# A change to a kernel

A Trainium2 kernel in raw Bass for eight cores. Each change is traced through the code before it is run; then its result is given, and at the end why.

## The inputs

From the reference program:

~~~python
kernel_name = 'mk_prb_d1_jaxref_2048_d8fb3e'
~~~

The reference program's inputs, by name, type and shape, before any split over the cores:

~~~text
L0_attn_q: float32 [4, 4096, 2048]
L0_attn_W_q: float32 [2048, 2048]
L0_attn_W_k: float32 [2048, 2048]
L0_attn_W_v: float32 [2048, 2048]
L0_attn_W_o: float32 [2048, 2048]
L0_ffn_w1: float32 [8192, 2048]
L0_ffn_b1: float32 [8192]
L0_ffn_ln_g: float32 [8192]
L0_ffn_ln_b: float32 [8192]
L0_ffn_w2: float32 [2048, 8192]
L0_ffn_b2: float32 [2048]
~~~

## The kernel

This version passes the check below. Parts that the changes do not touch are left out, as marked.

~~~python
import math
from contextlib import ExitStack
import numpy as np
import concourse.bass as bass
import concourse.mybir as mybir
from concourse.bass_utils import run_bass_kernel_spmd
F32 = mybir.dt.float32
BF16 = mybir.dt.bfloat16
FP8 = mybir.dt.float8e4
U8 = mybir.dt.uint8
AF = mybir.ActivationFunctionType
ALU = mybir.AluOpType
AX = mybir.AxisListType
MAGIC = 12582912.0
NEGBIG = -1.0e9
EPS = 1e-5
D = 2048
KV = 4096
OWN = 2048
INNER = 8192
DC = 16
NT = 32
NO = 16
SCALE = 1.0 / math.sqrt(D)
PE, DVE, ACT, POOL, SP = "pe", "dve", "act", "pool", "sp"
ENGS = (PE, DVE, ACT, POOL, SP)
class Prog:
    def __init__(self):
        self.nc = bass.Bass("TRN2", target_bir_lowering=False)
        self.q = {e: [] for e in ENGS}
        self.sems = {}
        self.cnt = {}
        self.passed = {e: {} for e in ENGS}
        self.phase = "0"
        self.dma_open = {}
        self.nbar = 0
    def sem(self, name):
        if name not in self.sems:
            self.sems[name] = self.nc.alloc_semaphore(name=name)
            self.cnt[name] = 0
        return self.sems[name]
    def bump(self, name, k):
        self.sem(name)
        self.cnt[name] += k
        return (name, self.cnt[name])
    def wait(self, eng, *toks):
        need = {}
        for t in toks:
            if t is not None and t[1] > need.get(t[0], 0):
                need[t[0]] = t[1]
        for name, v in need.items():
            if self.passed[eng].get(name, 0) < v:
                self.passed[eng][name] = v
                s = self.sem(name)
                self.q[eng].append(lambda e, s=s, v=v: e.wait_ge(s, v))
    def put(self, eng, fn, waits, sig=True):
        self.wait(eng, *waits)
        if not sig:
            self.q[eng].append(fn)
            return None
        tok = self.bump(f"{eng}_{self.phase}", 1)
        s = self.sems[tok[0]]
        self.q[eng].append(lambda e: fn(e).then_inc(s, 1))
        return tok
    def flush(self):
        todo = self.q
        self.q = {e: [] for e in ENGS}
        def run(items):
            def body(eng):
                for fn in items:
                    fn(eng)
            return body
# ... lines 73 to 77 left out
    def barrier(self, keep=()):
        for name, v in list(self.dma_open.items()):
            if name not in keep:
                self.wait(SP, (name, v))
                del self.dma_open[name]
        self.nbar += 1
        s, v = self.sem("bar"), 5 * self.nbar
        def stop(e):
            e.drain()
            e.nop().then_inc(s, 1)
            e.wait_ge(s, v)
        for eng in ENGS:
            self.q[eng].append(stop)
        self.flush()
    def dma(self, eng, slot, out, in_, *waits):
        self.wait(eng, *waits)
        tok = self.bump(slot, 16)
        self.dma_open[slot] = tok[1]
        s = self.sems[slot]
        self.q[eng].append(lambda e: e.dma_start(out=out, in_=in_).then_inc(s, 16))
        return tok
    def mm(self, out, lhsT, rhs, start, stop, *waits, sig=False):
        return self.put(PE, lambda e: e.matmul(out, lhsT, rhs, start=start, stop=stop), waits, sig)
    def tr(self, out, in_, ident, *waits, sig=False):
        return self.put(PE, lambda e: e.transpose(out, in_, ident), waits, sig)
    def act(self, out, in_, func, *waits, scale=1.0, bias=0.0, acc=None):
        return self.put(ACT, lambda e: e.activation(out, in_, func, bias=bias, scale=scale,
                                                    accum_out=acc), waits)
    def sgn8(self, out, in_, bias, *waits):
        return self.put(ACT, lambda e: e.activation(out, in_, AF.Sign, bias=bias, saturate=False),
                        waits)
    def acp(self, out, in_, *waits):
        return self.put(ACT, lambda e: e.copy(out, in_), waits)
    def vcp(self, out, in_, *waits):
        return self.put(DVE, lambda e: e.tensor_copy(out, in_), waits)
    def ts(self, out, in_, s1, s2, o1, o2, *waits):
        return self.put(DVE, lambda e: e.tensor_scalar(out, in_, s1, s2, o1, o2), waits)
    def ts1(self, out, in_, s1, o1, *waits):
        return self.put(DVE, lambda e: e.tensor_scalar(out, in_, s1, None, o1), waits)
    def tt(self, out, a, b, op, *waits):
        return self.put(DVE, lambda e: e.tensor_tensor(out, a, b, op), waits)
    def stt(self, out, a, s, b, o1, o2, *waits):
        return self.put(DVE, lambda e: e.scalar_tensor_tensor(out, a, s, b, o1, o2), waits)
    def red(self, out, in_, op, *waits, absv=False, neg=False):
        return self.put(DVE, lambda e: e.tensor_reduce(out, in_, axis=AX.X, op=op, negate=neg,
                                                       apply_absolute_value=absv), waits)
    def gtt(self, out, a, b, op, *waits):
        return self.put(POOL, lambda e: e.tensor_tensor(out, a, b, op), waits)
    def rcp(self, out, in_, *waits):
        return self.put(DVE, lambda e: e.reciprocal(out, in_), waits)
KB = 1024
R1, R2, R3, R4, BG, END = 0, 64 * KB, 136 * KB, 168 * KB, 186 * KB, 204 * KB
class Build(Prog):
    def declare(self):
        nc = self.nc
        def din(name, shape):
            return nc.dram_tensor(name, shape, F32, kind="ExternalInput").ap()
        def scr(name, shape, dt):
            return nc.dram_tensor(name, shape, dt, kind="Internal").ap()
# ... lines 137 to 146 left out
        self.b2_in = din("b2_in", [128, D])
# ... lines 148 to 150 left out
        self.y = nc.dram_tensor("y", [OWN, D], F32, kind="ExternalOutput").ap()
# ... lines 152 to 155 left out
        self.wq_scr = [scr("w1q_scr", [32, 128, 4096], FP8), scr("w2q_scr", [32, 128, 4096], FP8)]
        self.base_scr = scr("base_scr", [NO, 128, D], F32)
    def at(self, name, cols, dt, off):
        return self.nc.alloc_sbuf_tensor_at(name, [128, cols], dt, offset=self.org + off).ap()
    def banks(self, st, names, dts=None):
        out = []
        for n in names:
            dt = BF16 if n.startswith("T") else F32
            out.append(st.enter_context(self.nc.psum_tensor(n, [128, 1024 if dt == BF16 else 512],
                                                            dt)).ap())
        return out
    def init(self, st):
        nc = self.nc
        self.org = (nc.sbuf_base + 31) // 32 * 32
        off = [0]
        def const(name, cols, dt):
            size = cols * (2 if dt == BF16 else 4)
            t = self.at(name, cols, dt, off[0])
            off[0] += (size + 31) // 32 * 32
            return t
        self.ident = const("ident", 128, BF16)
        self.mask = const("mask", 256, F32)
        self.onesf = const("onesf", 128, F32)
# ... lines 179 to 185 left out
        self.RS = const("RS", 32, F32)
        self.NB = const("NB", 32, F32)
        self.QS = const("QS", 16, F32)
        self.BST = [const(f"BST{i}", 24, F32) for i in range(2)]
        self.DQ = const("DQ", 16, F32)
        self.D2 = const("D2", 16, F32)
        self.HS = [const(f"HS{i}", 32, F32) for i in range(2)]
        assert off[0] <= 3904
        self.org += 3904
        assert self.org + END <= nc.sbuf_usable_end
        self.WS = [self.at(f"WS{i}", 1024, F32, BG + 4 * KB * i) for i in range(4)]
        self.WS += [self.at(f"WS{4 + i}", 1024, F32, R4 + o * KB) for i, o in enumerate((8, 12, 4, 8))]
        self.O8 = [self.at(f"O8_{i}", 2048, FP8, o) for i, o in enumerate((BG + 16 * KB, R4 + 2 * KB))]
        identf = self.at("identf", 128, F32, R4)
        a = self.dma(SP, "i0", identf, self.ident_in)
        b = self.dma(SP, "i1", self.mask, self.mask_in)
        self.phase = "k"
        self.put(DVE, lambda e: e.memset(self.eps, EPS), ())
        self.put(DVE, lambda e: e.memset(self.nmag, -MAGIC), ())
        self.put(DVE, lambda e: e.memset(self.onesf, 1.0), ())
        self.c_tok = self.vcp(self.ident, identf, a, b)
        for eng in (ACT, PE, SP):
            self.wait(eng, self.c_tok)
    def tick(self, rate):
        self.due += rate
        while self.due >= 1.0:
            self.due -= 1.0
            if self.bg_n < self.bg_max:
                next(self.bg, None)
    def mean(self, wi):
        m = self.wm[wi]
        t = self.red(m[:, 3:4], self.absacc, ALU.add, self.stat_tok)
        t = self.mm(self.mean_ps[:, 0:1], self.onesf, m[:, 3:4], True, True, t, *self.mean_w, sig=True)
        t = self.ts(m[:, 0:1], self.mean_ps[:, 0:1], 1.0 / (D * INNER), 1e-5, ALU.mult, ALU.max, t)
        self.mean_rd = t
        self.mean_tok = self.rcp(m[:, 1:2], m[:, 0:1], t)
    def background(self):
        units = [(k, wi, u) for wi in range(2) for k in "sq" for u in range(128)]
        src = (self.w1_in, self.w2_in)
        ld, d, sto, in_buf = {}, {}, {}, {}
        self.loaded = 0
        ENG = {ACT: "a", POOL: "p", SP: "s"}
        self.wq_tok = [[[] for _ in range(32)] for _ in range(2)]
        self.bg_end = []
        def refill():
            while self.spare and self.loaded < len(units):
                n = self.loaded
                self.loaded += 1
                b, toks = self.spare.pop(0)
                _, wi, u = units[n]
                in_buf[n] = b
                ld[n] = self.dma(self.bg_eng, f"wl{ENG[self.bg_eng]}{b}", self.WS[b],
                                 src[wi][u // 2][:, (u % 2) * 1024:(u % 2 + 1) * 1024], *toks)
        def release(n, t):
            b = in_buf[n]
            if b in self.retire:
                self.retire.remove(b)
                self.retired[b] = t
            else:
                self.spare.append((b, (t,)))
            refill()
        def sign(n):
            _, wi, u = units[n]
            b = u // 2 % 2
            t = self.sgn8(self.O8[b][:, u % 2 * 1024:(u % 2 + 1) * 1024], self.WS[in_buf[n]], self.nmag,
                          d[n], sto.get(b), *self.o8_w)
            self.o8_w = ()
            release(n, t)
            if u % 2:
                sto[b] = self.dma(self.bg_eng, f"wst{ENG[self.bg_eng]}{b}",
                                  self.wq_scr[wi][u // 4][:, b * 2048:(b + 1) * 2048].bitcast(U8),
                                  self.O8[b].bitcast(U8), t)
                self.wq_tok[wi][u // 4].append(sto[b])
            self.bg_end = [t, *sto.values()]
        refill()
        yield
        for n, (kind, wi, u) in enumerate(units):
            if kind == "s":
                if u == 0 and n:
                    sign(n - 1)
                w = self.WS[in_buf[n]]
                t = self.act(w, w, AF.Abs, ld[n], acc=self.absacc[:, u:u + 1])
                release(n, t)
                self.stat_tok = t
            else:
                if u == 0:
                    self.mean(wi)
                w = self.WS[in_buf[n]]
                d[n] = self.ts(w, w, self.wm[wi][:, 1:2], MAGIC, ALU.mult, ALU.add, ld[n],
                               self.mean_tok)
                if u:
                    sign(n - 1)
            self.bg_n = n + 1
            yield
        sign(len(units) - 1)
    def phase_kq(self):
        st = ExitStack()
        W = [self.at(f"WKQ{j}", 4096, BF16, R2 + 8 * KB * j) for j in range(8)]
        T1 = [self.at("RT1a", 1024, F32, R2 + 64 * KB), self.at("RT1b", 1024, F32, R1 + 56 * KB)]
        T2 = [self.at("RT2a", 1024, F32, R2 + 68 * KB), self.at("RT2b", 1024, F32, R1 + 60 * KB)]
        XT = [self.at(f"XT{i}", 8192, BF16, R3 + 16 * KB * i) for i in range(2)]
        XA = [self.at(f"XA{i}", D, F32, R1 + 8 * KB * i) for i in range(4)]
        XN = [self.at(f"XN{i}", D, BF16, R1 + (32 + 4 * i) * KB) for i in range(3)]
        XQ = self.at("XQ", D, BF16, R1 + 44 * KB)
        XQT = [self.at(f"XQT{i}", D, BF16, R1 + (48 + 4 * i) * KB) for i in range(2)]
        TR = [self.at(f"TR{i}", 1024, F32, R4 + 4 * KB * i) for i in range(3)]
        KO = [self.at(f"KO{i}", 1024, BF16, R4 + (12 + 2 * i) * KB) for i in range(3)]
        self.QT = [self.at(f"QT{g}", 8192, BF16, R1 + 16 * KB * g) for g in range(4)]
        KP = [st.enter_context(self.nc.psum_tensor(f"KP{i}", [128, 1024], F32)).ap()
              for i in range(3)]
        TP = self.banks(st, ["TP0", "TP1"])
        MV, SD, RS, NB, QS = self.MV, self.SD, self.RS, self.NB, self.QS
# ... lines 298 to 302 left out
        pair_t, rope_mul, rope_t, ko_st, tr_ld, w_ld, xo_ld = {}, {}, {}, {}, {}, {}, {}
        own = lambda t: t % 2 == 0
        def load(t):
            if t < NT:
                xa_ld[t] = self.dma(SP, f"xa{t % 4}", XA[t % 4], self.x_in[t], xa_free.get(t - 4))
        def step_a(t):
            x = XA[t % 4]
            bst = self.BST[t % 2]
            for c in range(4):
                s = self.put(DVE, lambda e, c=c: e.bn_stats(bst[:, 6 * c:6 * c + 6],
                                                            x[:, 512 * c:512 * c + 512]),
                             (xa_ld[t],) if c == 0 else ())
            aggr[t] = self.put(DVE, lambda e: e.bn_aggr(MV[:, 2 * t:2 * t + 2], bst), (s,))
            rs_t[t] = self.act(SD[:, t:t + 1], MV[:, 2 * t + 1:2 * t + 2], AF.Sqrt, aggr[t],
                               bias=self.eps)
# ... lines 318 to 333 left out
        def step_c(t):
            i = t // 2
            x, q = XA[t % 4], QS[:, 8 * (i % 2):8 * (i % 2) + 8]
            a = self.red(q[:, 2:3], x, ALU.max, t32[t], absv=True)
            r = self.rcp(q[:, 3:4], SD[:, t:t + 1], r2_t[t])
            m = self.ts(self.amax[:, i:i + 1], q[:, 2:3], q[:, 3:4], 1e-5, ALU.mult, ALU.max, a, r)
            v = self.rcp(q[:, 4:5], self.amax[:, i:i + 1], m)
            s = self.ts(q[:, 5:6], q[:, 4:5], q[:, 3:4], 127.0, ALU.mult, ALU.mult, v)
            z = self.ts(x, x, q[:, 5:6], MAGIC, ALU.mult, ALU.add, s, xn_t[t])
            xq_t[t] = self.act(XQ, x, AF.Identity, z, xq_pe[0], bias=self.nmag)
            xa_free[t] = xq_t[t]
            load(t + 4)
        def transposes(src, dst, ready, *w):
            for h in range(2):
                for d in range(8):
                    pe = self.tr(TP[h][:, d * 128:(d + 1) * 128],
                                 src[:, (h * 8 + d) * 128:(h * 8 + d + 1) * 128], self.ident,
                                 ready, tp_free[h], sig=(d == 7))
                tp_free[h] = self.acp(dst[:, h * 1024:(h + 1) * 1024], TP[h], pe, *w)
            return pe, tp_free[1]
        def step_p(t):
            b = t // 4
            dst = XT[b % 2][:, (t % 4) * 2048:(t % 4 + 1) * 2048]
            xn_pe[t], xt_t[t] = transposes(XN[t % 3], dst, xn_t[t], pair_t.get(8 * (b - 2) + 7),
                                           xo_st.get(t - 8))
            if own(t):
                xo_st[t] = self.dma(SP, f"xos{t // 2 % 4}", self.xo_scr[t // 2], dst, xt_t[t])
        def step_q(t):
            i = t // 2
            xq_pe[0], ev = transposes(XQ, XQT[i % 2], xq_t[t], xqt_st.get(i - 2))
            xqt_st[i] = self.dma(SP, f"xqs{i % 2}", self.xq_scr[i], XQT[i % 2], ev)
        def trig(s):
            if s < 96:
                tr_ld[s] = self.dma(SP, f"tr{s % 3}", TR[s % 3], self.tr_in[s], rope_mul.get(s - 3))
        def xo_load(g):
            b = 8 + g
            for z in range(4):
                i = 4 * g + z
                t = 2 * i
                xo_ld[b, z] = self.dma(SP, f"xol{b % 2}{z}", XT[b % 2][:, z * 2048:(z + 1) * 2048],
                                       self.xo_scr[i], xo_st[t], pair_t[8 * (b - 2) + 7],
                                       *(xo_st[4 * (b - 2) + y] for y in (0, 2) if b < 10))
# ... lines 376 to 388 left out
        def rope(s):
# ... lines 390 to 407 left out
            else:
                qo = self.QT[b - 8][:, j * 1024:(j + 1) * 1024]
                gone = ()
                if s == 64:
                    gone = (rope_t[63], xn_pe[31], xq_pe[0], xn_t[31], xq_t[30], xn_st[29], xn_st[30],
                            xn_st[31], xqt_st[14], xqt_st[15])
                self.tt(qo[:, 0:512], t1[:, 0:512], t2[:, 512:1024], ALU.subtract, a, m, *gone)
                rope_t[s] = self.tt(qo[:, 512:1024], t2[:, 0:512], t1[:, 512:1024], ALU.add)
            trig(s + 3)
        for t in range(4):
            load(t)
        for j in range(8):
            w_ld[j, False] = self.dma(POOL, f"wkq{j}", W[j], self.wk_in[j],
                                      xa_ld[3] if j > 1 else None)
        for s in range(3):
            trig(s)
        plan = {}
        for t in range(NT):
            s0 = 2 * t - 11
            plan.setdefault(s0, []).append((step_a, t))
            plan.setdefault(s0 + 1, []).append((step_b, t))
            plan.setdefault(s0 + 2, []).append((step_p, t))
            if own(t):
                plan.setdefault(s0 + 2, []).append((step_c, t))
                plan.setdefault(s0 + 3, []).append((step_q, t))
        for s in range(min(plan), 96):
            if s >= 0:
                pair(s)
            for fn, t in plan.get(s, ()):
                fn(t)
            if s >= 0:
                if s >= 55 and s % 8 == 7 and s // 8 < 10:
                    xo_load(s // 8 - 6)
                rope(s)
            if s == 3:
                next(self.bg)
            elif s > 3:
                self.tick(1.1 if s < 64 else 2.0)
        while self.bg_n < 128:
            next(self.bg)
        self.pair_t, self.rope_t, self.ko_st, self.xn_st, self.xqt_st = pair_t, rope_t, ko_st, xn_st, xqt_st
        e = [rope_mul[93], rope_mul[94], rope_mul[95]]
        self.bank = [e[0], e[0], e[1], e[1], e[2], e[2], tp_free[0], tp_free[1]]
        self.o8_w = (e[0],)
        for b in (4, 5):
            self.spare.append((b, (e[2], ko_st[61], ko_st[62], ko_st[63])))
        st.close()
    def pieces(self):
        order = [("x", 0, q) for q in range(8)]
        order += [("x", e, q) for e in (1, 2, 3) for q in (6, 7, 5, 4, 3, 2, 1, 0)]
        order += [("v", v, 0) for v in range(16)]
        order += [("o", e, q) for e in range(4) for q in range(4)]
        self.order = order[::-1]
        self.U = [self.at(f"U{i}", 2048, BF16, R3 + 4 * KB * i) for i in range(8)]
        self.u_at, self.u_ld = {}, {}
        self.left = {}
    def fetch(self, slot, *waits):
        if not self.order:
            return
        kind, e, q = self.order[-1]
        if kind == "o" and slot > 5:
            self.left[slot] = waits
            return
        p = self.order.pop()
        dst = self.U[slot]
        if kind != "x":
            src = self.wv_in[e] if kind == "v" else self.wo_in[4 * e + q]
            tok = self.dma(POOL, f"uw{slot}", dst, src, *waits)
        else:
            src = self.xn_scr[4 * q:4 * q + 4, :, e * 512:(e + 1) * 512].rearrange("k p c -> p k c")
            dst = dst.rearrange("p (k c) -> p k c", k=4)
            tok = self.dma(SP, f"u{slot}", dst, src, *waits, *(self.xn_st[4 * q + z] for z in range(4)))
        self.u_at[p], self.u_ld[p] = slot, tok
    def phase_att(self):
        self.phase = "a"
        st = ExitStack()
        B = self.banks(st, [f"AT{i}" for i in range(8)])
        bank = self.bank
        QT = self.QT
        KBL = [self.at(f"KB{i}", 8192, BF16, R3 + 16 * KB * i) for i in range(2)]
        po = [0, 6 * KB, 20 * KB, 42 * KB]
        P = [self.at(f"P{g}", (8 * g + 6) * 512, BF16, R2 + po[g]) for g in range(4)]
        NBM, LB, CC = [self.at(n, 128, F32, R4 + 4 * KB + 512 * k)
                       for k, n in enumerate(("NBM", "LB", "CC"))]
        SS = self.at("SS", 64, F32, R4 + 4 * KB + 1536)
        DT = [self.at(f"DT{i}", 128, BF16, R4 + 6 * KB + 256 * i) for i in range(4)]
        self.AXT = self.at("AXT", 16 * 2048, BF16, R1)
        AXT = self.AXT
        s_bank, p_bank = (6, 7, 0, 1), (2, 3)
        kb_ld, kb_pe, exp_t, rc_t, dt_pe, pt_ev = {}, {}, {}, {}, {}, {}
        nS, ndt, nev = [0], [0], [0]
        todo, due = [], []
        self.mean_ps, self.mean_w, self.bg_max, self.bg_eng = B[2], [bank[2]], 512, POOL
        def kload(n):
            deps = [self.ko_st[8 * n + j] for j in range(8)]
            free = (self.pair_t[87], self.pair_t[95])[n] if n < 2 else kb_pe[n - 2]
            kb_ld[n] = self.dma(SP, f"kb{n % 2}", KBL[n % 2], self.kt_scr[n], free, *deps)
        def pdst(i, kb, n):
            g, il = i // 4, i % 4
            if kb <= 2 * g:
                v = P[g][:, kb * 2048:(kb + 1) * 2048].rearrange("p (k c) -> p k c", c=512)
                return v[:, 0:n, il * 128:(il + 1) * 128]
            b = (8 * g + 4) * 512
            v = P[g][:, b:b + 1024].rearrange("p (k c) -> p k c", c=256)
            return v[:, 0:n, (il - 2) * 128:(il - 1) * 128]
        def unit(kb, i):
            g, il = i // 4, i % 4
            w = min(512, 128 * (2 * i + 2) - 512 * kb)
            z = s_bank[nS[0] % 4]
            nS[0] += 1
            S = B[z]
            for d in range(DC):
                c = (d // 2) * 1024 + (d % 2) * 512
                t = self.mm(S[:, 0:w], QT[g][:, c + il * 128:c + il * 128 + 128],
                            KBL[kb % 2][:, c:c + w], d == 0, d == DC - 1,
                            self.rope_t[71 + 8 * g], kb_ld[kb], bank[z], sig=(d == DC - 1))
            kb_pe[kb] = t
            col = i * 8 + kb
            if kb == i // 2:
                off = 256 * i - 512 * kb
                t = self.tt(S[:, off:off + 256], S[:, off:off + 256], self.mask, ALU.add, t)
            t = self.red(NBM[:, col:col + 1], S[:, 0:w], ALU.max, t, neg=True)
            bank[z] = exp_t[i] = self.act(pdst(i, kb, w // 128),
                                          S[:, 0:w].rearrange("p (k c) -> p k c", c=128), AF.Exp, t,
                                          bias=NBM[:, col:col + 1], acc=LB[:, col:col + 1])
        def final(i):
            k, c0, ss = i // 2 + 1, i * 8, SS[:, 4 * i:4 * i + 4]
            a = self.red(ss[:, 0:1], NBM[:, c0:c0 + k], ALU.min, exp_t[i])
            b = self.act(CC[:, c0:c0 + k], NBM[:, c0:c0 + k], AF.Exp, a, scale=-1.0, bias=ss[:, 0:1])
            c = self.tt(LB[:, c0:c0 + k], LB[:, c0:c0 + k], CC[:, c0:c0 + k], ALU.mult, b)
            c = self.red(ss[:, 1:2], LB[:, c0:c0 + k], ALU.add, c)
            c = self.rcp(ss[:, 2:3], ss[:, 1:2], c)
            rc_t[i] = self.ts1(CC[:, c0:c0 + k], CC[:, c0:c0 + k], ss[:, 2:3], ALU.mult, c)
        def ptrans(i):
            for kb in range(i // 2 + 1):
                n = min(4, 2 * i + 2 - 4 * kb)
                m = ndt[0]
                ndt[0] += 1
                dt, z, col = DT[m % 4], p_bank[m % 2], i * 8 + kb
                t = self.ts1(dt, self.ident, CC[:, col:col + 1], ALU.mult, rc_t[i], dt_pe.get(m - 4))
                v = pdst(i, kb, n)
                for k in range(n):
                    dt_pe[m] = self.mm(B[z][:, k * 128:(k + 1) * 128], v[:, k, :], dt, True, True, t,
                                       exp_t[i], bank[z], sig=(k == n - 1))
                src = B[z][:, 0:n * 128].rearrange("p (k c) -> p k c", c=128)
                bank[z] = (self.acp if m % 2 else self.vcp)(v, src, dt_pe[m])
                pt_ev[i, m % 2] = bank[z]
                yield
        def sprinkle(n):
            while n and todo:
                if next(todo[0], todo) is todo:
                    todo.pop(0)
                else:
                    n -= 1
        kload(0)
        kload(1)
        for kb in range(8):
            for i in range(2 * kb, 16):
                unit(kb, i)
                if i < 2 * kb + 2:
                    final(i)
                    due.append((nS[0] + 2, ptrans(i)))
                while due and due[0][0] <= nS[0]:
                    todo.append(due.pop(0)[1])
                sprinkle(1 if kb < 3 else 2 if kb < 6 else 4)
                self.tick(1.45)
                if kb == 0 and i == 0:
                    bank[2] = self.mean_rd
            if kb < 6:
                kload(kb + 2)
        for z in range(8):
            self.fetch(z, kb_pe[6 + z // 4])
        def attx(e, g, idx):
            set_ = ((4, 5, 6, 7), (0, 1, 2, 3))[idx % 2]
            ready = [t for i in range(4 * g, 4 * g + 4) for t in (pt_ev.get((i, 0)), pt_ev.get((i, 1)))]
            kbs = [2 * g, 2 * g + 1] + list(range(2 * g - 1, -1, -1))
            for y, kb in enumerate(kbs):
                p = ("x", e, kb)
                U = self.U[self.u_at[p]]
                for k in range(4):
                    kc = 4 * kb + k
                    off = 128 * max(0, (kc - 8 * g) // 2)
                    if kb <= 2 * g:
                        mov = P[g][:, kc * 512 + off:(kc + 1) * 512]
                    else:
                        c = (8 * g + 4) * 512 + k * 256
                        mov = P[g][:, c + off - 256:c + 256]
                    for d in range(4):
                        stop = y == len(kbs) - 1 and k == 3
                        t = self.mm(B[set_[d]][:, off:512],
                                    U[:, k * 512 + d * 128:k * 512 + (d + 1) * 128], mov,
                                    y == 0 and k == 0, stop, self.u_ld[p], bank[set_[d]], *ready,
                                    sig=(stop or (k == 3 and d == 3)))
                        if stop:
                            dst = AXT[:, (e * 4 + d) * 2048 + g * 512:(e * 4 + d) * 2048 + (g + 1) * 512]
                            bank[set_[d]] = (self.acp if d % 2 else self.vcp)(dst, B[set_[d]], t)
                            self.ax_ev[d % 2] = bank[set_[d]]
                    sprinkle(2)
                if (g == 3 if e == 0 else kb >= 2 * g):
                    self.fetch(self.u_at[p], t)
                self.tick(1.5)
# ... lines 609 to 617 left out
    def phase_ffn(self):
# ... lines 619 to 623 left out
        AXT = self.AXT
        AVT = self.at("AVT", 16 * 2048, BF16, R2)
        H = [self.at(f"H{i}", INNER, F32, R1 + 32 * KB * i) for i in range(2)]
        Q2T = [self.at(f"Q2T{i}", 64 * 256, BF16, R2 + 32 * KB * i) for i in range(2)]
        QB = [self.at(f"QB{i}", 2048, BF16, R2 + (64 + 4 * i) * KB) for i in range(2)]
        JK = self.at("JK", 1024, BF16, R4)
        DQ, D2, HS = self.DQ, self.D2, self.HS
        XQ = [self.at(f"XQF{i}", D, BF16, R4 + (4 + 4 * i) * KB) for i in range(2)]
        B1 = [self.at(f"B1_{i}", 512, F32, R4 + (12 + 2 * i) * KB) for i in range(2)]
        BA = [self.at(f"BA{i}", 512, F32, R4 + 16 * KB + 2 * KB * i) for i in range(2)]
        B2 = self.at("B2", 512, F32, R4 + 16 * KB)
        XR = [self.at(f"XR{i}", 512, F32, o) for i, o in
              enumerate((R2 + 64 * KB, R4 + 12 * KB, R4 + 14 * KB))]
        BS = [self.at(f"BS{i}", 512, F32, R2 + (66 + 2 * i) * KB) for i in range(3)]
        W1A = [self.at(f"W1A{i}", 4096, FP8, o) for i, o in
               enumerate((R2 + 64 * KB, R2 + 68 * KB, R3 + 24 * KB, R3 + 28 * KB))]
        W1B = [self.at(f"W1B{i}", 4096, FP8, BG + 2 * KB + 4 * KB * i) for i in range(4)]
        W2 = [self.at(f"W2_{i}", 4096, FP8, R3 + 4 * KB * i) for i in range(4)]
        GB = [self.at(f"GB{i}", 1024, F32, R3 + (16 + 4 * i) * KB) for i in range(4)]
        NW2 = 4
        f1_free = {0: self.bank[2], 1: self.bank[3]}
        tp_free = [self.bank[0], self.bank[1]]
        yp_free = {z: self.bank[4 + z] for z in range(4)}
        ax_ev = list(self.ax_ev)
        self.mean_ps, self.mean_w = F1[0], [f1_free[0]]
        ny = [0]
        av_pe, av_ev = {}, {}
        w1_ld, w1_pe = {}, {}
        def w1load(k, *w):
            if k < 256:
                buf = (W1A if k < 32 else W1B)[k % 4]
                w1_ld[k] = self.dma(SP, f"w1{k % 4}", buf, self.wq_scr[0][k % 32],
                                    w1_pe.get(k - 4) if k % 32 or k > 32 else None,
                                    *self.wq_tok[0][k % 32], *w)
        self.bg_eng = SP
        for v in range(16):
            p = ("v", v, 0)
            U = self.U[self.u_at[p]]
            if v == 13:
                self.retire = {4, 5}
            for g in range(4):
                n = ny[0] % 4
                ny[0] += 1
                for d in range(DC):
                    t = self.mm(YP[n], U[:, d * 128:(d + 1) * 128],
                                AXT[:, d * 2048 + g * 512:d * 2048 + (g + 1) * 512], d == 0,
                                d == DC - 1, self.u_ld[p], *ax_ev, yp_free[n], sig=(d == DC - 1))
                yp_free[n] = av_ev[g] = self.acp(AVT[:, v * 2048 + g * 512:v * 2048 + (g + 1) * 512],
                                                 YP[n], t)
                self.tick(1.45)
            av_pe[v] = t
            self.fetch(self.u_at[p], t)
        f1_free[0] = self.mean_rd
        w1load(0, av_pe[0])
        w1load(1, av_pe[0])
        w1load(2, *self.left[6])
        w1load(3, *self.left[7])
        dq_t = self.ts(DQ, self.amax, self.wm[0][:, 0:1], 1.0 / 127.0, ALU.mult, ALU.mult)
        b1_ld, b1_free, xq_ld, xq_pe = {}, {}, {}, {}
        w2_ld, w2_pe, ba_ld, y_t, y_st = {}, {}, {}, {}, {}
        h_free, hsq = {}, {}
        gb_ld, gb_free, qb_pe = {}, {}, {}
        q2_pe, q2_ev, d2_t, b_st = {}, {}, {}, {}
        nf, nq, nyo = [0], [0], [0]
        jk = [None]
        yorder = [(2 * g + z, e) for g in range(8) for e in range(4) for z in range(2)]
        def xload(i, *w):
            if i < NO:
                xq_ld[i] = self.dma(SP, f"xqf{i % 2}", XQ[i % 2], self.xq_scr[i], xq_pe.get(i - 2),
                                    self.xqt_st[i], *w)
        def w2load(k, *w):
            if k < 256:
                w2_ld[k] = self.dma(SP, f"w2{k % NW2}", W2[k % NW2], self.wq_scr[1][k % 32],
                                    w2_pe.get(k - NW2), *self.wq_tok[1][k % 32], *w)
        def b1load(n, *w):
            if n < 128:
                c = n % 16
                b1_ld[n] = self.dma(POOL, f"b1{n % 2}", B1[n % 2], self.b1_in[:, c * 512:(c + 1) * 512],
                                    b1_free.get(n - 2), *w)
        gbuf = lambda n: 2 + n % 2 if n < 16 else n % 4
        def gbload(n, *w):
            if n < 128:
                c = (n % 16) // 2
                src = (self.g_in, self.be_in)[n % 2][:, c * 1024:(c + 1) * 1024]
                gb_ld[n] = self.dma(POOL, f"gb{gbuf(n)}", GB[gbuf(n)], src, gb_free.get(gbuf(n)), *w)
        def baload(n, *w):
            if n < 64:
                i, e = yorder[n]
                ba_ld[n] = self.dma(POOL, f"ba{n % 2}", BA[n % 2],
                                    self.base_scr[i][:, e * 512:(e + 1) * 512], y_st.get(n - 2),
                                    b_st[i, e], *w)
        def ffn1(g, fill):
            grp = (2 * g, 2 * g + 1)
            for c in range(16):
                n = 16 * g + c
                bk = {i: (2 * n + i) % 2 for i in grp}
                for z in range(2):
                    k = 2 * n + z
                    wbuf = (W1A if k < 32 else W1B)[k % 4]
                    for i in grp:
                        m = bk[i]
                        for d in range(8):
                            dd = 8 * z + d
                            t = self.mm(F1[m], XQ[i % 2][:, dd * 128:(dd + 1) * 128],
                                        wbuf[:, d * 512:(d + 1) * 512], dd == 0, dd == 15,
                                        w1_ld[k], xq_ld[i], f1_free[m], sig=(d == 7))
# ... lines 730 to 755 left out
        def pass2(g):
# ... lines 757 to 808 left out
            def quant(u):
                i, q = units[u]
                hq = H[i % 2][:, q * 2048:(q + 1) * 2048]
                n = nq[0] + u
                a = self.ts(hq, hq, HS[i % 2][:, 27:28], MAGIC, ALU.mult, ALU.add, s_t[i])
                qt[u] = self.ts1(QB[n % 2], hq, MAGIC, ALU.subtract, a, qb_pe.get(n - 2), *self.qb_w)
                self.qb_w = ()
                h_free[i % 2, q] = qt[u]
# ... lines 817 to 819 left out
            for u in range(8):
# ... lines 821 to 823 left out
                for z in range(2):
# ... lines 825 to 829 left out
                    tp_free[z] = self.acp(q2[:, o:o + 8, i % 2, :],
                                          TP[z].rearrange("p (o q) -> p o q", q=128), t,
                                          q2_pe.get(g - 2))
                    q2_ev[g] = tp_free[z]
                    qb_pe[n] = t
                if u < 6:
                    quant(u + 2)
                yield
                if g < 7:
                    yield
            nq[0] += 8
        def ffn2(g, fill):
            at = None
            for e in range(4):
                for rz in range(8):
                    k = 32 * g + 8 * e + rz
                    for t in range(2):
# ... lines 847 to 849 left out
                        for o in range(8):
                            oc = 8 * rz + o
                            pe = self.mm(YP[bk], Q2T[g % 2][:, oc * 256 + t * 128:oc * 256 + t * 128 + 128],
                                         W2[k % NW2][:, o * 512:(o + 1) * 512], oc == 0, oc == 63,
                                         w2_ld[k], q2_ev[g], yp_free[bk], sig=(o == 7))
                        w2_pe[k] = pe
                        if rz == 7:
                            y_t[n] = self.stt(BA[n % 2], YP[bk], D2[:, i:i + 1], BA[n % 2], ALU.mult,
                                              ALU.add, pe, ba_ld[n], d2_t[i])
                            yp_free[bk] = y_t[n]
                            y_st[n] = self.dma(POOL, f"yo{n % 2}",
                                               self.y[i * 128:(i + 1) * 128, e * 512:(e + 1) * 512],
                                               BA[n % 2], y_t[n])
                            baload(n + 2)
                    w2load(k + NW2)
                    if at != "ready" or (g == 6 and 8 * e + rz > 26):
                        at = next(fill, None)
                        if g == 6 and at is None:
                            at = "ready" if 8 * e + rz > 18 else None
            q2_pe[g] = pe
        assert not self.retire
        gone = [self.retired[4], self.retired[5]]
        xload(0, *gone)
        xload(1, *gone)
        b1load(0, *gone)
        b1load(1, *gone)
        def ticks(rate):
            while True:
                self.tick(rate)
                yield
        self.qb_w = ()
        ffn1(0, ticks(0.75))
        f1_end = w1_pe[31]
        xr_ld, xr_free = {}, {}
        cells = [(e, i) for e in range(4) for i in range(NO)]
        def xrload(n, *w):
            if n < 64:
                e, i = cells[n]
                xr_ld[n] = self.dma(SP, f"xr{n % 3}", XR[n % 3],
                                    self.x_in[2 * i][:, e * 512:(e + 1) * 512], xr_free.get(n - 3), *w)
        for n in range(3):
            xrload(n, f1_end, b1_free[15])
        gbload(0, f1_end)
        gbload(1, f1_end)
        self.bg_eng = ACT
        for b in (6, 7):
            self.spare.append((b, (f1_end, *gone)))
        fill = pass2(0)
        normed = False
        b2_ld = self.dma(SP, "b2", B2, self.b2_in[:, 0:512])
        for n, (e, i) in enumerate(cells):
            bk = ny[0] % 4
            ny[0] += 1
            for v in range(16):
                p = ("o", e, v // 4)
                t = self.mm(YP[bk], AVT[:, v * 2048 + i * 128:v * 2048 + i * 128 + 128],
                            self.U[self.u_at[p]][:, (v % 4) * 512:(v % 4 + 1) * 512], v == 0, v == 15,
                            self.u_ld[p], av_ev[i // 4], yp_free[bk], sig=(v == 15 or i == 15))
                if i == 15 and v % 4 == 3:
                    self.fetch(self.u_at[p], t)
            yp_free[bk] = self.tt(BS[n % 3], YP[bk], XR[n % 3], ALU.add, t, xr_ld[n],
                                  b_st.get(cells[n - 3][::-1] if n > 2 else None), f1_end)
            xr_free[n] = yp_free[bk]
            a = self.tt(BS[n % 3], BS[n % 3], B2, ALU.add, yp_free[bk], b2_ld)
            b_st[i, e] = self.dma(SP, f"bs{n % 3}", self.base_scr[i][:, e * 512:(e + 1) * 512],
                                  BS[n % 3], a)
            xrload(n + 3)
            if i == 15 and e < 3:
                b2_ld = self.dma(SP, "b2", B2, self.b2_in[:, (e + 1) * 512:(e + 2) * 512], a)
            if n > 3 and n % 2 == 0 and not normed:
                normed = next(fill) == "normed"
            if n == 48:
                self.retire = {6, 7}
            if n < 58:
                self.tick(0.8)
        assert normed
        o_end = [t, a, b_st[13, 3], b_st[14, 3], b_st[15, 3]]
        for _ in self.bg:
            pass
        assert not self.retire
        for i in (2, 3):
            xload(i, self.retired[6], self.retired[7])
        for k in range(32, 36):
            w1load(k, *self.bg_end)
        for n in (16, 17):
            b1load(n, *o_end)
# ... lines 936 to 939 left out
        for n in range(2):
            baload(n, *o_end, *self.bg_end)
        self.qb_w = (b_st[13, 3], b_st[14, 3], b_st[15, 3])
        next(fill)
        ffn1(1, fill)
        for _ in fill:
# ... lines 946 to 948 left out
            ffn2(g, fill)
            if g < 6:
                ffn1(g + 2, fill)
            for _ in fill:
                pass
        self.barrier()
        st.close()
    def build(self):
        self.declare()
        self.due, self.bg_n, self.bg_max = 0.0, 0, 128
        self.bg_eng, self.spare = ACT, [(b, ()) for b in range(4)]
        self.retire, self.retired = set(), {}
        st = ExitStack()
        with st:
            with self.nc.Block() as block:
                self.block = block
                self.init(st)
                self.bg = self.background()
                self.phase_kq()
                self.pieces()
                self.phase_att()
                self.phase_ffn()
        return self.nc
def lay_out(inputs):
    x = np.asarray(inputs["L0_attn_q"], dtype=np.float32)
    f = lambda n: np.asarray(inputs[n], dtype=np.float32)
    perm = np.concatenate([np.arange(0, D, 2), np.arange(1, D, 2)])
    def pairs(w):
        w = w[:, perm].reshape(16, 128, 2, 8, 128)
        return np.ascontiguousarray(w.transpose(3, 1, 0, 2, 4).reshape(8, 128, 4096))
# ... lines 979 to 986 left out
    w2 = np.ascontiguousarray(w2.reshape(64, 128, 2048))
    rep = lambda v: np.ascontiguousarray(np.broadcast_to(v[None, :], (128, v.shape[0])))
    b1, g, be, b2 = (rep(f(n)) for n in ("L0_ffn_b1", "L0_ffn_ln_g", "L0_ffn_ln_b", "L0_ffn_b2"))
    inv = 1.0 / (10000.0 ** (np.arange(0, D, 2, dtype=np.float64) / D))
    ang = np.outer(np.arange(KV, dtype=np.float64), inv)
    cos, sin = np.cos(ang).T, np.sin(ang).T
    ident = np.eye(128, dtype=np.float32)
    tri = np.tril(np.ones((128, 128), np.float32))
    causal = np.where(tri > 0, 0.0, np.float32(NEGBIG)).astype(np.float32)
    def trig(rows, scale):
        n = len(rows) // 512
        c = (cos[:, rows] * scale).astype(np.float32).reshape(8, 128, n, 512)
        s = (sin[:, rows] * scale).astype(np.float32).reshape(8, 128, n, 512)
        t = np.concatenate([c, s], axis=3).transpose(2, 0, 1, 3)
        return np.ascontiguousarray(t.reshape(8 * n, 128, 1024))
# ... lines 1002 to 1011 left out
    for core in range(2 * x.shape[0]):
# ... lines 1013 to 1020 left out
def kernel(**inputs):
    maps, owners = lay_out(inputs)
    nc = Build().build()
    res = run_bass_kernel_spmd(nc, maps, core_ids=list(range(len(maps))))
    x = inputs["L0_attn_q"]
    out = np.empty((x.shape[0], KV, D), dtype=np.float32)
    for core, r in enumerate(res.results):
        bi, own = owners[core]
        out[bi][own] = r["y"]
    return out
~~~

## The check

Each version is built for the chip and then run in the instruction-level simulator with its race detector on. The run must end, and the outputs must be finite and agree with the reference within bounds. A version can fail by a data race, a semaphore race, a deadlock, NaN or inf, wrong values, a read of memory that it has not written, or a refusal by the build. The simulator fills memory that was never written with NaN and refuses most reads of bytes that still belong to an earlier tile.

## Change 1, to the kernel above

~~~diff
--- before.py
+++ after.py
@@ -195,7 +195,8 @@
         assert self.org + END <= nc.sbuf_usable_end
         self.WS = [self.at(f"WS{i}", 1024, F32, BG + 4 * KB * i) for i in range(4)]
         self.WS += [self.at(f"WS{4 + i}", 1024, F32, R4 + o * KB) for i, o in enumerate((8, 12, 4, 8))]
-        self.O8 = [self.at(f"O8_{i}", 2048, FP8, o) for i, o in enumerate((BG + 16 * KB, R4 + 2 * KB))]
+        self.O8 = [self.at(f"O8_{i}", 2048, FP8, o) for i, o in
+                   enumerate((BG + 16 * KB, R4 + 2 * KB, R4, R4 + 16 * KB))]
         identf = self.at("identf", 128, F32, R4)
         a = self.dma(SP, "i0", identf, self.ident_in)
         b = self.dma(SP, "i1", self.mask, self.mask_in)
@@ -219,10 +220,16 @@
         t = self.ts(m[:, 0:1], self.mean_ps[:, 0:1], 1.0 / (D * INNER), 1e-5, ALU.mult, ALU.max, t)
         self.mean_rd = t
         self.mean_tok = self.rcp(m[:, 1:2], m[:, 0:1], t)
+    def o8_retire(self):
+        for b, toks in [f for f in self.o8_free if f[0] in self.o8_gone]:
+            self.o8_free.remove((b, toks))
+            self.o8_gone.remove(b)
+            self.o8_end[b] = toks
     def background(self):
         units = [(k, wi, u) for wi in range(2) for k in "sq" for u in range(128)]
         src = (self.w1_in, self.w2_in)
-        ld, d, sto, in_buf = {}, {}, {}, {}
+        ld, d, in_buf = {}, {}, {}
+        ob = [0]
         self.loaded = 0
         ENG = {ACT: "a", POOL: "p", SP: "s"}
         self.wq_tok = [[[] for _ in range(32)] for _ in range(2)]
@@ -246,17 +253,21 @@
             refill()
         def sign(n):
             _, wi, u = units[n]
-            b = u // 2 % 2
+            toks = ()
+            if u % 2 == 0:
+                ob[0], toks = self.o8_free.pop(0)
+            b, h = ob[0], u // 2 % 2
             t = self.sgn8(self.O8[b][:, u % 2 * 1024:(u % 2 + 1) * 1024], self.WS[in_buf[n]], self.nmag,
-                          d[n], sto.get(b), *self.o8_w)
-            self.o8_w = ()
+                          d[n], *toks)
             release(n, t)
             if u % 2:
-                sto[b] = self.dma(self.bg_eng, f"wst{ENG[self.bg_eng]}{b}",
-                                  self.wq_scr[wi][u // 4][:, b * 2048:(b + 1) * 2048].bitcast(U8),
-                                  self.O8[b].bitcast(U8), t)
-                self.wq_tok[wi][u // 4].append(sto[b])
-            self.bg_end = [t, *sto.values()]
+                s = self.dma(self.bg_eng, f"wst{ENG[self.bg_eng]}{b}",
+                             self.wq_scr[wi][u // 4][:, h * 2048:(h + 1) * 2048].bitcast(U8),
+                             self.O8[b].bitcast(U8), t)
+                self.wq_tok[wi][u // 4].append(s)
+                self.o8_free.append((b, (s,)))
+                self.o8_retire()
+            self.bg_end = [t, *(t for _, k in self.o8_free for t in k)]
         refill()
         yield
         for n, (kind, wi, u) in enumerate(units):
@@ -448,7 +459,8 @@
         self.pair_t, self.rope_t, self.ko_st, self.xn_st, self.xqt_st = pair_t, rope_t, ko_st, xn_st, xqt_st
         e = [rope_mul[93], rope_mul[94], rope_mul[95]]
         self.bank = [e[0], e[0], e[1], e[1], e[2], e[2], tp_free[0], tp_free[1]]
-        self.o8_w = (e[0],)
+        tail = (*e, ko_st[61], ko_st[62], ko_st[63])
+        self.o8_free = [(0, ()), (1, tail), (2, tail), (3, tail)]
         for b in (4, 5):
             self.spare.append((b, (e[2], ko_st[61], ko_st[62], ko_st[63])))
         st.close()
@@ -490,12 +502,13 @@
         NBM, LB, CC = [self.at(n, 128, F32, R4 + 4 * KB + 512 * k)
                        for k, n in enumerate(("NBM", "LB", "CC"))]
         SS = self.at("SS", 64, F32, R4 + 4 * KB + 1536)
-        DT = [self.at(f"DT{i}", 128, BF16, R4 + 6 * KB + 256 * i) for i in range(4)]
+        DT = [self.at(f"DT{i}", 128, BF16, R4 + 6 * KB + 256 * i) for i in range(8)]
         self.AXT = self.at("AXT", 16 * 2048, BF16, R1)
         AXT = self.AXT
-        s_bank, p_bank = (6, 7, 0, 1), (2, 3)
-        kb_ld, kb_pe, exp_t, rc_t, dt_pe, pt_ev = {}, {}, {}, {}, {}, {}
-        nS, ndt, nev = [0], [0], [0]
+        s_bank, p_bank = (6, 7, 0, 1, 4, 5), (2, 3)
+        kb_ld, kb_pe, exp_t, rc_t, dt_t, pt_ev = {}, {}, {}, {}, {}, {}
+        nS, nev = [0], [0]
+        dt_free = [(m, None) for m in range(8)]
         todo, due = [], []
         self.mean_ps, self.mean_w, self.bg_max, self.bg_eng = B[2], [bank[2]], 512, POOL
         def kload(n):
@@ -513,7 +526,7 @@
         def unit(kb, i):
             g, il = i // 4, i % 4
             w = min(512, 128 * (2 * i + 2) - 512 * kb)
-            z = s_bank[nS[0] % 4]
+            z = s_bank[nS[0] % 6]
             nS[0] += 1
             S = B[z]
             for d in range(DC):
@@ -538,20 +551,31 @@
             c = self.red(ss[:, 1:2], LB[:, c0:c0 + k], ALU.add, c)
             c = self.rcp(ss[:, 2:3], ss[:, 1:2], c)
             rc_t[i] = self.ts1(CC[:, c0:c0 + k], CC[:, c0:c0 + k], ss[:, 2:3], ALU.mult, c)
+        def diag(i, kb):
+            m, free = dt_free.pop(0)
+            col = i * 8 + kb
+            dt_t[i, kb] = m, self.ts1(DT[m], self.ident, CC[:, col:col + 1], ALU.mult, rc_t[i], free)
         def ptrans(i):
-            for kb in range(i // 2 + 1):
+            blocks = range(i // 2 + 1)
+            for kb in blocks[:2]:
+                diag(i, kb)
+            yield
+            for kb in blocks:
                 n = min(4, 2 * i + 2 - 4 * kb)
-                m = ndt[0]
-                ndt[0] += 1
-                dt, z, col = DT[m % 4], p_bank[m % 2], i * 8 + kb
-                t = self.ts1(dt, self.ident, CC[:, col:col + 1], ALU.mult, rc_t[i], dt_pe.get(m - 4))
+                m, t = dt_t[i, kb]
+                y = nev[0] % 2
+                nev[0] += 1
+                z = p_bank[y]
                 v = pdst(i, kb, n)
                 for k in range(n):
-                    dt_pe[m] = self.mm(B[z][:, k * 128:(k + 1) * 128], v[:, k, :], dt, True, True, t,
-                                       exp_t[i], bank[z], sig=(k == n - 1))
+                    t = self.mm(B[z][:, k * 128:(k + 1) * 128], v[:, k, :], DT[m], True, True, t,
+                                exp_t[i], bank[z], sig=(k == n - 1))
+                dt_free.append((m, t))
                 src = B[z][:, 0:n * 128].rearrange("p (k c) -> p k c", c=128)
-                bank[z] = (self.acp if m % 2 else self.vcp)(v, src, dt_pe[m])
-                pt_ev[i, m % 2] = bank[z]
+                bank[z] = (self.acp if y else self.vcp)(v, src, t)
+                pt_ev[i, y] = bank[z]
+                if kb + 2 < len(blocks):
+                    diag(i, kb + 2)
                 yield
         def sprinkle(n):
             while n and todo:
@@ -566,7 +590,9 @@
                 unit(kb, i)
                 if i < 2 * kb + 2:
                     final(i)
-                    due.append((nS[0] + 2, ptrans(i)))
+                    due.append((nS[0] + 3, ptrans(i)))
+                    if len(todo) + len(due) < 4:
+                        next(due[-1][1])
                 while due and due[0][0] <= nS[0]:
                     todo.append(due.pop(0)[1])
                 sprinkle(1 if kb < 3 else 2 if kb < 6 else 4)
@@ -660,7 +686,8 @@
             p = ("v", v, 0)
             U = self.U[self.u_at[p]]
             if v == 13:
-                self.retire = {4, 5}
+                self.retire, self.o8_gone = {4, 5}, {2, 3}
+                self.o8_retire()
             for g in range(4):
                 n = ny[0] % 4
                 ny[0] += 1
@@ -685,7 +712,8 @@
         gb_ld, gb_free, qb_pe = {}, {}, {}
         q2_pe, q2_ev, d2_t, b_st = {}, {}, {}, {}
         nf, nq, nyo = [0], [0], [0]
-        jk = [None]
+        assert not self.o8_gone
+        jk = [self.o8_end[2][0]]
         yorder = [(2 * g + z, e) for g in range(8) for e in range(4) for z in range(2)]
         def xload(i, *w):
             if i < NO:
@@ -868,7 +896,7 @@
                             at = "ready" if 8 * e + rz > 18 else None
             q2_pe[g] = pe
         assert not self.retire
-        gone = [self.retired[4], self.retired[5]]
+        gone = [self.retired[4], self.retired[5], *self.o8_end[2], *self.o8_end[3]]
         xload(0, *gone)
         xload(1, *gone)
         b1load(0, *gone)
@@ -896,7 +924,7 @@
             self.spare.append((b, (f1_end, *gone)))
         fill = pass2(0)
         normed = False
-        b2_ld = self.dma(SP, "b2", B2, self.b2_in[:, 0:512])
+        b2_ld = self.dma(SP, "b2", B2, self.b2_in[:, 0:512], *gone)
         for n, (e, i) in enumerate(cells):
             bk = ny[0] % 4
             ny[0] += 1
@@ -958,6 +986,7 @@
         self.due, self.bg_n, self.bg_max = 0.0, 0, 128
         self.bg_eng, self.spare = ACT, [(b, ()) for b in range(4)]
         self.retire, self.retired = set(), {}
+        self.o8_gone, self.o8_end = set(), {}
         st = ExitStack()
         with st:
             with self.nc.Block() as block:
~~~

### Trace

1. Hunks, in order.
   - `O8` grows from 2 to 4 buffers of 2 KiB: BG+16K, R4+2K, R4, R4+16K.
   - `o8_retire` is new. `sign` pops its buffer from `o8_free`, and `h` picks the `wq_scr` half. Semaphores `wst{eng}{b}` now run over b = 0..3, and `bg_end` is rebuilt from `o8_free`.
   - The end of `phase_kq` fills `o8_free` with `tail` tokens.
   - `DT` grows from 4 to 8, `s_bank` gains banks 4 and 5, and `dt_free` replaces `dt_pe`.
   - `diag` and `ptrans` are restructured to run two diagonals ahead. The due delay goes from 2 to 3, with priming.
   - FFN: retirement at v == 13, an assert, `jk`, `gone`, and the wait on `b2_ld`.
   - `build` initialises `o8_gone` and `o8_end`.

2. Space in R4 (18 KiB) during attention: O8_2 takes 0..2K, O8_1 2..4K, NBM/LB/CC/SS 4..5.75K, DT 6K+8*256 = 8K, WS4 8..12K, WS5 12..16K, O8_3 16..18K. Nothing overlaps.

3. Do the older tenants of the new O8 slots end first? O8_2 lies in TR[0] (93 % 3 = 0) and O8_3 in KO[2] (62 % 3 = 2). `tail` holds `rope_mul[93..95]` and `ko_st[61..63]`, which covers both. O8_0 has no wait, but BG+16..18K lies past WS3 and has no earlier tenant. Signs start only after `bg_n` reaches 128, because `bg_max` is 128 in kq, so `o8_free` exists before the first pop.

4. Does `sign` keep each buffer safe? An even u pops (b, toks) and waits on toks; the odd u writes the other half, stores, and appends (b, (s,)). At most one buffer is out at a time, so the list never empties, even with two left. A semaphore `wstp2` gets its next DMA only after a sign that waited for the earlier store, so one DMA is in flight per semaphore. That is what the Trainium skill's DMA page asks for where it warns against two DMAs in flight sharing one. `h = u//2 % 2` keeps the DRAM columns as before.

5. Retirement: at v == 13 free members of {2, 3} move to `o8_end`, and one in use moves at its next odd sign. The remaining 12 ticks of 1.45 give about 17 units, so `assert not self.o8_gone` holds. The comprehension in `o8_retire` is built before the removals. At unit 511, u = 127 is odd, so `bg_end` holds the stores of buffers 0 and 1. The W1B loads over O8_0 therefore wait on the right store.

6. FFN tenants. JK occupies R4..R4+2K, over O8_2; `jk` starts as its store token, though the use of `jk` is left out. B2 at R4+16K overlies O8_3, and its load now takes `*gone`, which holds `o8_end[3]`. BA[0], in the same place, loads later behind `o_end`, whose adds read B2. XQF, B1 and XR start at R4+4K or above and stop at R4+16K.

7. Banks 4 and 5 as score banks: `bank[4]` and `bank[5]` begin as `e[2]` = `rope_mul[95]`, the token for KP2 (95 % 3 = 2). Each unit leaves its exp token there. The exp follows the DVE maximum, so it covers both readers. `attx` waits on `bank[set_[d]]`.

8. DT slots: a generator holds at most two diagonals. Priming happens only when `len(todo) + len(due) < 4`, so at most three primed generators hold six. An unprimed one draws two when it becomes the head. Eight suffice and `dt_free.pop(0)` always finds one. The reuse wait is the PE token of the block's last matmul. n is 2 or 4, so that matmul is always signalled and `t` is not None there. DT[4..7] overlie TR[1]; their writes follow DT[0]'s on DVE, in the same sine half of that tile.

9. `ptrans` order: blocks use `y` alternately, and evacuations alternate DVE with ACT. `pt_ev[i, y]` keeps the last token on each engine. Transposes read `v` before the evacuation overwrites it, through `t`. All waits name tokens already emitted, so no cycle forms.

10. Does the longer delay push transposes into a bank that `attx` uses? The unit counter runs to 72. i = 12 becomes due at 70 and i = 13 at 71. At 70 four of i = 12's seven blocks run; at 71 its last three and one of i = 13; at 72 four more, making five. Two blocks of i = 13 remain, plus eight each for i = 14 and 15: 18. With delay 2 the remainder is 16.

11. `attx` for g = 0 has two kb of four k, each with `sprinkle(2)`: 16 steps. If that is the first call, its set is (4,5,6,7), clear of banks 2 and 3, and two blocks are left over. In the next call, with set (0,1,2,3), a transpose with start=True would land on partial sums in banks 2 and 3. The wait on `bank[z]` would not prevent this, since it names an earlier evacuation. The PSUM page says a second `first_mm` makes the first group overwrite rather than add, without an error.

12. The driver of `attx` (lines 609 to 617) is left out. Those lines must also move i = 14 and 15 from `due` to `todo`, since with either delay the printed loop never pops them. Whether the driver empties `todo` after the first call is not shown, so step 11 stays a possible fault, not a certain one. The first set avoids banks 2 and 3, which shows that the sharing was planned for; a drain there would close it.

13. Remaining places: `mean` still uses B[2] with `bank[2] = self.mean_rd` after the first unit. The semaphore additions are four (p and s, buffers 2 and 3). No new operand form appears.

14. Weighing: the buffer pool, its retirement and the wider banks all close in printed lines. The riskiest new access with a printed closing is the B2 load over O8_3, closed by `*gone`. The one open risk is the two extra transpose blocks of steps 10 and 11, if the hidden driver does not drain. The forecast leans towards a pass, with that reservation.

Verdict before the run: it passes the check (chance of passing: 60 in 100).

### Result

The version passed the check. It also gave the right result on a Trainium2 chip.

## Why change 1 passed

A near version failed with a data race:

~~~text
RaceCondition: Single-core race (core 0)
READ(DT5_134) without proper synchronization with prior op WRITE(DT5_134) which is DVE instruction #940, but this READ is only synchronized with DVE instructions through #939.
Prior Instruction I-21298 : DVE TensorScalarPtr out=[dt.bfloat16@DT5_134_set:[[128, 128], [1, 128]]] in=[dt.bfloat16@ident_44_set:[[128, 128], [1, 128]], dt.float32@CC_127_set+106:[[128, 128], [1, 1]]] op0=AluOpType.mult reverse0=False op1=AluOpType.bypass reverse1=False apply_transpose=False is_tensor_scalar_addr=False is_scalar_tensor_tensor=False is_tensor_tensor_scan=False negate_second_output=False  update:S[dve_a]++1
[cut]
~~~

From that version to this one:

~~~diff
--- before.py
+++ after.py
@@ -507,6 +507,7 @@
         AXT = self.AXT
         s_bank, p_bank = (6, 7, 0, 1, 4, 5), (2, 3)
-        kb_ld, kb_pe, exp_t, rc_t, dt_t, dt_pe, pt_ev = {}, {}, {}, {}, {}, {}, {}
-        nS, ndt, nev = [0], [0], [0]
+        kb_ld, kb_pe, exp_t, rc_t, dt_t, pt_ev = {}, {}, {}, {}, {}, {}
+        nS, nev = [0], [0]
+        dt_free = [(m, None) for m in range(8)]
         todo, due = [], []
         self.mean_ps, self.mean_w, self.bg_max, self.bg_eng = B[2], [bank[2]], 512, POOL
@@ -552,8 +553,7 @@
             rc_t[i] = self.ts1(CC[:, c0:c0 + k], CC[:, c0:c0 + k], ss[:, 2:3], ALU.mult, c)
         def diag(i, kb):
-            m, col = ndt[0], i * 8 + kb
-            ndt[0] += 1
-            dt_t[i, kb] = m, self.ts1(DT[m % 8], self.ident, CC[:, col:col + 1], ALU.mult, rc_t[i],
-                                      dt_pe.get(m - 8))
+            m, free = dt_free.pop(0)
+            col = i * 8 + kb
+            dt_t[i, kb] = m, self.ts1(DT[m], self.ident, CC[:, col:col + 1], ALU.mult, rc_t[i], free)
         def ptrans(i):
             blocks = range(i // 2 + 1)
@@ -566,11 +566,12 @@
                 y = nev[0] % 2
                 nev[0] += 1
-                dt, z = DT[m % 8], p_bank[y]
+                z = p_bank[y]
                 v = pdst(i, kb, n)
                 for k in range(n):
-                    dt_pe[m] = self.mm(B[z][:, k * 128:(k + 1) * 128], v[:, k, :], dt, True, True, t,
-                                       exp_t[i], bank[z], sig=(k == n - 1))
+                    t = self.mm(B[z][:, k * 128:(k + 1) * 128], v[:, k, :], DT[m], True, True, t,
+                                exp_t[i], bank[z], sig=(k == n - 1))
+                dt_free.append((m, t))
                 src = B[z][:, 0:n * 128].rearrange("p (k c) -> p k c", c=128)
-                bank[z] = (self.acp if y else self.vcp)(v, src, dt_pe[m])
+                bank[z] = (self.acp if y else self.vcp)(v, src, t)
                 pt_ev[i, y] = bank[z]
                 if kb + 2 < len(blocks):
@@ -591,5 +592,6 @@
                     final(i)
                     due.append((nS[0] + 3, ptrans(i)))
-                    next(due[-1][1])
+                    if len(todo) + len(due) < 4:
+                        next(due[-1][1])
                 while due and due[0][0] <= nS[0]:
                     todo.append(due.pop(0)[1])
~~~

The easiest place to break was reuse of a `DT` slot. Diagonals are now written ahead, so they are not consumed in the order they are written. The near version picked `DT[m % 8]` and looked up `dt_pe.get(m - 8)` while the program was being traced. If that older block's matmul was not yet traced, the lookup gave `None` and no wait was emitted.

The message fits this. CC element 106 is 13*8+2, so the write is `diag(13, 2)`. Counting the printed loops from 0, it is diagonal 53 and `diag(13, 1)` is diagonal 45; both map to slot 5. The reader is likely the matmul of block (13, 1), the next block traced after that write. Its bank wait probably names the preceding `vcp`, consistent with "#939", one short of write #940. By the same count, `diag(12, 6)` overwrote the slot of unread `diag(13, 0)`.

In this version `m, free = dt_free.pop(0)` takes only slots not used before, or slots that `dt_free.append((m, t))` returned after their last reading matmul was traced, and the write into a returned slot waits on that matmul. `if len(todo) + len(due) < 4:` limits how many slots are held ahead. The deciding rule comes from the code: a token must exist when the wait is traced.

The trace in hindsight. The forecast was right. Step 8 decided it: free list and reuse token close the `DT` risk, though step 14 ranked the B2 load as riskiest. One detail of step 6 is false: `XR[0]` is at R2+64K, outside R4, and only `XR[1]` and `XR[2]` lie in R4+12K..R4+16K; none of the three touches an O8 buffer, so the step's conclusion stands. Step 10 recounts correctly: 18 blocks left, against 16 with delay 2. Steps 11 and 12 rested on the left-out driver of `attx`. This version leaves two blocks over after the first call if that driver starts with g = 0 and does not drain `todo`; the passing run and correct chip result show that they did no harm there, but not which hidden line arranges it. Step 3's use of `KO[2]` rests on left-out lines of `rope`.

To carry over. When a change writes ring slots ahead and consumes them in another order, check that each reuse token already exists when the wait is traced; a lookup that can give `None` drops the wait silently.
